# A change to a kernel

A Trainium2 kernel in raw Bass. Each change is traced through the code before it is run; then its result is given, and at the end why.

## The inputs

From the reference program:

~~~python
kernel_name = 'mk_decoder_postln_d2_seqx_r4_f9ab96'
~~~

The reference program's inputs, by name, type and shape:

~~~text
x: float32 [32, 256, 256]
ctx_1024: float32 [32, 256, 256]
mask_BxS2_bf1: bool [32, 256]
L0_attn_Wq: float32 [256, 1024]
L0_attn_bq: float32 [1024]
L0_attn_Wk: float32 [256, 1024]
L0_attn_bk: float32 [1024]
L0_attn_Wv: float32 [256, 1024]
L0_attn_bv: float32 [1024]
L0_attn_Wo: float32 [1024, 256]
L0_attn_bo: float32 [256]
L0_xattn_igate_w: float32 [8, 768]
L0_xattn_igate_b: float32 [8]
L0_xattn_fgate_w: float32 [8, 768]
L0_xattn_fgate_b: float32 [8]
L0_xattn_out_w: float32 [256]
L0_ffn_w_gate: float32 [1024, 256]
L0_ffn_w_up: float32 [1024, 256]
L0_ffn_w_down: float32 [256, 1024]
L1_attn_norm_w: float32 [256]
L1_attn_norm_b: float32 [256]
L1_attn_in_w: float32 [256, 1024]
L1_attn_in_b: float32 [1024]
L1_attn_conv_w: float32 [512, 4]
L1_attn_conv_b: float32 [512]
L1_attn_bc_w: float32 [512, 32]
L1_attn_bc_b: float32 [32]
L1_attn_dtr_w: float32 [512, 16]
L1_attn_dtr_b: float32 [16]
L1_attn_dt_w: float32 [16, 512]
L1_attn_dt_b: float32 [512]
L1_attn_out_w: float32 [512, 256]
L1_attn_out_b: float32 [256]
L1_xattn_Wq: float32 [256, 256]
L1_xattn_bq: float32 [256]
L1_xattn_Wkv: float32 [256, 512]
L1_xattn_bkv: float32 [512]
L1_xattn_Wp: float32 [256, 256]
L1_xattn_bp: float32 [256]
L1_ffn_weight: float32 [256, 256]
~~~

## The kernel

This version passes the check below. Parts that the changes do not touch are left out, as marked.

~~~python
from contextlib import ExitStack
import numpy as np
import concourse.bass as bass
from concourse import mybir
B, S, D = 32, 256, 256
P = 128
TB, KC = S // P, D // P
SLOTS = 2
TURNS = B // SLOTS
AH, AD = 16, 64
POOL = 4
INNER = AH * AD
# ... lines 13 to 18 stand in the diff
NS = 16
TAPS = 4
DT_MIN, DT_MAX = 0.001, 0.1
DECAY_SPAN = 68.0
XH, XD = 16, 16
QPIECES, KPIECES = (0, 0, 1, 0, 2, 1), (0, 1, 0, 2, 0, 1)
SK = len(QPIECES) * XD + 1
HB = P // XD
EPS = 1e-5
MAGIC = 1.5 * 2.0 ** 23
NEG = -2.0 ** 100
LNS = 7
ARENA = 11536
K_DVE = 207
def constants():
    f = np.float32
    tok = np.arange(S).reshape(TB, P).T
    ident = np.eye(P, dtype=f)
    pool = np.zeros((P, TB, POOL), f)
    pool[:, :, 0] = tok == 0
    for c in range(1, POOL):
        pool[:, :, c] = ((tok > 64 * (c - 1)) & (tok <= 64 * c)) / 64.0
# ... lines 41 to 47 stand in the diff
    row = 0
    for n in range(NS):
        rate = float(f(DT_MAX)) * (n + 1)
        for tokens in np.array_split(np.arange(S), int(np.ceil(rate * S / DECAY_SPAN))):
# ... lines 52 to 56 left out
            if len(after):
                decu[row, tokens], decc[row, after] = np.exp(rate * (tokens - end)), np.exp(rate * (end - after))
                rep[[n, NS + n], [0, 1], row] = 1.0
                row += 1
# ... lines 61 to 67 stand in the diff
    ALU, ACT, AX = mybir.AluOpType, mybir.ActivationFunctionType, mybir.AxisListType
    MUL, ADD, SUB, MAX, MIN = ALU.mult, ALU.add, ALU.subtract, ALU.max, ALU.min
    V, T, G, A = nc.vector, nc.tensor, nc.gpsimd, nc.scalar
# ... lines 71 to 74 left out
    with ctx:
        ctx.enter_context(nc.allow_non_contiguous_dma(reason="small vectors of the prologue"))
        def sb(name, shape, dt=f32):
            return ctx.enter_context(nc.sbuf_tensor(name, shape, dt))
        def sem(name):
            return ctx.enter_context(nc.semaphore(name))
        PS = ctx.enter_context(nc.psum_tensor("PS", [P, 8, 512], f32))
        ident = sb("ident", [P, P])
        identb = sb("identb", [P, P], bf16)
        amask = sb("amask", [P, TB * HC])
# ... lines 85 to 90 stand in the diff
        mhalf = sb("mhalf", [P, 16])
        ones8 = sb("ones8", [MH, S])
# ... lines 93 to 96 left out
        hw_b = sb("hw_b", [P, D])
# ... lines 98 to 150 left out
        with ExitStack() as early:
            def tmp(name, shape, dt=f32):
                return early.enter_context(nc.sbuf_tensor(name, shape, dt))
# ... lines 154 to 194 left out
            def _(sp):
                sp.wait_ge(tiles_set, 1)
                def load(dst, src):
                    loads[0] += 1
                    sp.dma_start(dst, src).then_inc(w_loaded, 16)
# ... lines 200 to 209 left out
                for t, n in ((bqT, "L0_attn_bq"), (bkT, "L0_attn_bk"), (bvT, "L0_attn_bv"), (inb, "L1_attn_in_b"),
                             (cb, "L1_attn_conv_b"), (dtb, "L1_attn_dt_b")):
                    load(t[:], a[n].rearrange("(k p) -> p k", p=P))
# ... lines 213 to 218 stand in the diff
                             (hw_b, "L0_xattn_out_w")):
                    load(t[:], row(n))
                load(bv_b[:], row("L1_xattn_bkv", D))
# ... lines 222 to 340 left out
            def _(act):
# ... lines 342 to 370 left out
                for r in range(IC):
                    act.wait_ge(vals_made, r + 1)
                    at = 1 + 2 * (r % 2)
                    A.activation(valsT[:, 2 * r:2 * r + 2, :], PS[:, at:at + 2, 0:D], ACT.Copy).then_inc(vals_kept, 1)
                for n in range(3):
                    for half in range(2):
                        act.wait_ge(tern_turned, 2 * n + half + 1)
                        at = 2048 * (1 + half)
# ... lines 379 to 386 left out
            def _(dve):
                count = [0]
                def link(ins):
                    count[0] += 1
                    ins.then_inc(pro_dve, 1)
                    dve.wait_ge(pro_dve, count[0])
# ... lines 393 to 414 left out
                for n in range(3):
                    dve.wait_ge(raw_loaded, 16 * (n + 1))
                    V.tensor_reduce(wsum[:, n:n + 1], wraw[:], axis=AX.X, op=ADD,
                                    apply_absolute_value=True).then_inc(mean_summed, 1)
# ... lines 419 to 425 left out
                    V.tensor_tensor(wtb[:], wt1, wraw[:], SUB).then_inc(tern_made, 1)
                    dve.wait_ge(tern_made, n + 1)
        def pair(name, shape, dt=f32):
            return [sb(f"{name}{s}", shape, dt) for s in range(SLOTS)]
        xin = pair("xin", [P, TB, D])
# ... lines 431 to 441 stand in the diff
        stats = pair("stats", [P, TB, 6])
        mv = pair("mv", [P, TB, 2])
        rstd = pair("rstd", [P, TB])
        small = pair("small", [P, 8, TB])
        arena = [sb(f"arena{s}", [P, ARENA]) for s in range(SLOTS)]
        def carve(s, at, *dims):
            n = int(np.prod(dims))
            flat = arena[s][:, at:at + n]
            if len(dims) == 1:
                return flat
            names = " ".join("abcd"[:len(dims)])
            return flat.rearrange(f"p ({names}) -> p {names}", **dict(zip("abcd", dims)))
# ... lines 454 to 457 left out
        FA = [carve(s, 256, S) for s in range(SLOTS)]
        LF = [carve(s, 512, S) for s in range(SLOTS)]
# ... lines 460 to 475 stand in the diff
        TH = [carve(s, 1024, FI) for s in range(SLOTS)]
        P2 = [carve(s, 2048, TB, FI) for s in range(SLOTS)]
# ... lines 478 to 495 left out
        def half(s, at, n):
            return carve(s, at, n // 2).bitcast(bf16)
        QK = [carve(s, 0, 2, KC * S) for s in range(SLOTS)]
        QKH = [half(s, 1024, 2 * KC * S).rearrange("p (o n) -> p o n", o=2) for s in range(SLOTS)]
        QKR = [carve(s, 1536, 2, KC * S) for s in range(SLOTS)]
        QKM = [half(s, 2560, 2 * KC * S).rearrange("p (o n) -> p o n", o=2) for s in range(SLOTS)]
# ... lines 502 to 514 stand in the diff
            return [sem(n) for n in names]
        x_in = [sem(f"x_in{s}") for s in range(SLOTS)]
# ... lines 517 to 556 stand in the diff
            eng.wait_ge(what, i * SLOTS + (s + 1))
        def nth(eng, what, i, per_turn, n):
            eng.wait_ge(what, i * per_turn + n)
        def settled(eng):
            eng.sem_inc(passed, 1)
# ... lines 562 to 572 left out
        XLOADS, CLOADS = 4 * 16, 2 * 16
# ... lines 574 to 611 left out
        def _(g):
            with g.Fori(0, TURNS) as i:
                def pow_half(s, k):
                    nth(g, ln_var, i, LNS * SLOTS, SLOTS * k + s + 1)
                    G.tensor_tensor(rstd[s][:], rstd[s][:], mhalf[:, 0:TB], ALU.pow).then_inc(ln_rstd, 1)
# ... lines 617 to 619 left out
                    last.then_inc(x_added, 1)
                for s in PAIR:
# ... lines 622 to 646 stand in the diff
                    pow_half(s, 2)
                for s in PAIR:
# ... lines 649 to 657 left out
                with g.If(branch(g, i)):
                    for s in PAIR:
# ... lines 660 to 662 left out
                        G.affine_select(out=diag, in_=diag, compare_op=ALU.is_ge, fill=0.0, base=0,
                                        pattern=[[0, 2], [1, P]], channel_multiplier=-1).then_inc(ss_masked, 1)
# ... lines 665 to 671 left out
                for s in PAIR:
                    g.wait_ge(c_in[s], i * CLOADS + CLOADS)
# ... lines 674 to 678 left out
                    G.tensor_scalar(STK[s][1][SK - 1:SK], mrow[s][:].unsqueeze(1).broadcast_to([1, XH, S]),
                                    -NEG, NEG, MUL, ADD).then_inc(mask_placed, 1)
                once(g, mask_placed, i, SLOTS - 1)
                for s in PAIR:
                    pow_half(s, 5)
                for s in PAIR:
# ... lines 685 to 691 stand in the diff
                    count[0] += 1
                    ins.then_inc(act_chain, 1)
                    act.wait_ge(act_chain, i * K_ACT + count[0])
                def keep(dst, ps, made, kept, s, n=1):
                    once(act, made, i, s)
                    A.activation(dst, ps, ACT.Copy).then_inc(kept, 1)
# ... lines 698 to 703 left out
                for s in PAIR:
                    once(act, sc_less_max, i, s)
                    A.activation(SC[s], SC[s], ACT.Exp).then_inc(sc_exp, 1)
# ... lines 707 to 710 left out
                for s in PAIR:
# ... lines 712 to 714 left out
                    A.activation(LF[s][0:MH], FA[s][0:MH], ACT.Ln, bias=1.0).then_inc(logsig, 1)
                for s in PAIR:
                    once(act, gm_turned, i, s)
                    ps = bank(s, 1)[:, 256:256 + 4 * MH].rearrange("p (g t h) -> p g t h", g=2, t=TB)
                    A.activation(GT[s], ps, ACT.Copy)
                    A.activation(EM[s], ps[:, 1], ACT.Exp, scale=-1.0).then_inc(em_made, 1)
                for s in PAIR:
                    once(act, em_made, i, s)
                    for r in range(4):
                        nth(act, rm_cast, i, 4 * SLOTS, 4 * s + r + 1)
                        for u in range(2):
                            h = 2 * r + u
                            ps = bank(s, 2 + r % 2)[:, u * S:(u + 1) * S]
                            A.activation(DC[s][:, h, 0:S], ps, ACT.Exp, scale=-1.0, bias=GT[s][:, 0, 0, h:h + 1])
# ... lines 729 to 734 stand in the diff
                                 ACT.Copy).then_inc(q_kept, 1)
                for tb in range(TB):
                    for s in PAIR:
                        nth(act, gu_made, i, TB * SLOTS, SLOTS * tb + s + 1)
                        A.activation(TH[s], bank(s, 0, 2), ACT.Tanh, scale=small[s][:, 2, tb:tb + 1]).then_inc(th_made, 1)
                for s in PAIR:
                    once(act, p2_scaled, i, s)
                    for tb in range(TB):
                        last = A.activation(P2[s][:, tb, :], P2[s][:, tb, :], ACT.Copy, bias=MAGIC,
                                            scale=small[s][:, 5, tb:tb + 1])
                    last.then_inc(p2_shifted, 1)
                for tb in range(TB):
                    for s in PAIR:
                        nth(act, r_turned, i, TB * SLOTS, SLOTS * tb + s + 1)
                        A.activation(RT16[s][:, :, tb * P:(tb + 1) * P],
                                     bank(s, tb).bitcast(bf16).rearrange("p (q n) -> p q n", q=FC),
                                     ACT.Copy).then_inc(r_kept, 1)
                for s in PAIR:
                    once(act, n_turned, i, s)
                    for kc in range(KC):
                        last = A.activation(xT[s][:, kc, :], bank(s, 0)[:, kc * S:(kc + 1) * S], ACT.Identity,
                                            scale=nwb[:, 0, kc:kc + 1], bias=nwb[:, 1, kc:kc + 1])
# ... lines 757 to 787 left out
                with act.Else():
                    for s in PAIR:
                        once(act, dt_made, i, s)
                        for n in range(NS):
                            if n >= 2:
                                nth(act, yc_made, i, NS * SLOTS, NS * s + n - 1)
                            A.activation(AB[s][n % 2][:, :, 1:], DT[s][:, :, 1:], ACT.Exp,
                                         scale=-float(n + 1)).then_inc(ab_made, 1)
# ... lines 796 to 806 left out
                def stack(s, r):
                    o, pair_ = divmod(r, XH // 2)
                    nth(act, placed, i, XH * SLOTS, XH * s + r + 1)
                    rows = SK - o
                    dst = STK[s][o][0:rows, 2 * pair_:2 * pair_ + 2, :].rearrange("p h n -> p (h n)")
                    if o == 0:
                        A.activation(dst, bank(s, r % 4)[0:rows], ACT.Identity, bias=maskrow[0:rows]).then_inc(stacked, 1)
                    else:
                        A.activation(dst, bank(s, r % 4)[0:rows], ACT.Copy).then_inc(stacked, 1)
                def weights(s, h):
# ... lines 817 to 819 left out
                    A.activation(PT[s][h % 2], bank(s, h % 2).rearrange("p (t n) -> p t n", t=TB), ACT.Exp,
                                 scale=XD ** -0.5).then_inc(pt_made, 1)
# ... lines 822 to 824 left out
                for s in PAIR:
                    once(act, mx_turned, i, s)
# ... lines 827 to 832 stand in the diff
                    keep(xT[s][:], turned(s), x5_turned, x5_kept, s)
                assert count[0] == K_ACT, count[0]
        @block.tensor
        def _(pe):
            with pe.Fori(0, TURNS) as i:
# ... lines 838 to 843 left out
                def product(dst, lhs, rhs, n):
                    for k in range(n):
                        last = T.matmul(dst, lhs(k), rhs(k), start=(k == 0), stop=(k == n - 1))
                    return last
                def toks(tb):
                    return slice(tb * P, (tb + 1) * P)
                for s in PAIR:
                    pe.wait_ge(x_in[s], i * XLOADS + XLOADS)
                    turn(s, xin[s], x_turned)
                    pe.wait_ge(c_in[s], i * CLOADS + CLOADS)
                    turn(s, cin[s], c_turned, 2)
                for s in PAIR:
                    once(pe, x_kept, i, s)
                    for tb in range(TB):
                        dst = bank(s, 1)[:, tb * HC:(tb + 1) * HC]
# ... lines 859 to 868 left out
                for s in PAIR:
# ... lines 870 to 873 left out
                    last.then_inc(att_out, 1)
# ... lines 875 to 877 left out
                for s in PAIR:
                    once(pe, x1_kept, i, s)
                    once(pe, c_kept, i, s)
                    dst = bank(s, 1)[0:64, 0:S]
# ... lines 882 to 886 left out
                for s in PAIR:
                    once(pe, gm_made, i, s)
                    settled(pe)
                    for g2 in range(2):
                        for tb in range(TB):
                            at = 256 + (2 * g2 + tb) * MH
# ... lines 893 to 913 stand in the diff
                    nth(pe, decay_made, i, 4 * SLOTS, 4 * s + 4)
# ... lines 915 to 927 stand in the diff
                    for kc in range(KC):
                        for tb in range(TB):
                            last = T.transpose(b16[:, kc * S + tb * P:kc * S + (tb + 1) * P],
                                               QB16[s][:, tb, kc * P:(kc + 1) * P], identb[:])
                    last.then_inc(q_turned, 1)
                for tb in range(TB):
                    for s in PAIR:
# ... lines 935 to 942 left out
                        last.then_inc(gu_made, 1)
                for tb in range(TB):
                    for s in PAIR:
# ... lines 946 to 949 left out
                        last.then_inc(r_turned, 1)
# ... lines 951 to 1067 left out
                def scores_of(s, h):
# ... lines 1069 to 1076 left out
                    last.then_inc(s_made, 1)
                def turn_maxima(s):
# ... lines 1079 to 1081 left out
                    last.then_inc(mx_turned, 1)
                def shifted(s, h):
# ... lines 1084 to 1087 left out
                    for sb_ in range(TB):
                        dst = bank(s, h % 2)[:, sb_ * S:(sb_ + 1) * S]
                        T.matmul(dst, STK[s][1][0:SK, h, toks(sb_)], STK[s][0][0:SK, h, :], start=True, stop=False)
                        last = T.matmul(dst, maxput[:, h:h + 1].broadcast_to([P, P]), MT3[s], start=False, stop=True)
# ... lines 1092 to 1101 stand in the diff
                    stacks(1, r)
                    scores_of(0, r)
# ... lines 1104 to 1110 left out
                turn_maxima(1)
                for h in range(XH):
# ... lines 1113 to 1119 stand in the diff
                for s in PAIR:
                    once(pe, ao_kept, i, s)
# ... lines 1122 to 1124 left out
                    last.then_inc(xproj_made, 1)
# ... lines 1126 to 1132 left out
                                       lambda k: sgT[:, k, :], KC)
                    last.then_inc(y_made, 1)
# ... lines 1135 to 1142 stand in the diff
                    count[0] += 1
                    ins.then_inc(dve_chain, 1)
                    dve.wait_ge(dve_chain, i * K_DVE + count[0])
                def ln_stats(s, src):
# ... lines 1147 to 1153 left out
                    V.tensor_scalar(rstd[s][:], mv[s][:, :, 1], EPS, None, ADD).then_inc(ln_var, 1)
# ... lines 1155 to 1167 left out
                for s in PAIR:
# ... lines 1169 to 1172 left out
                    V.tensor_tensor(SC[s].rearrange("p t h c -> p (t h) c"), SC[s].rearrange("p t h c -> p (t h) c"),
                                    AM[s].rearrange("p t h -> p (t h)").unsqueeze(2).broadcast_to([P, TB * AH, POOL]),
                                    SUB).then_inc(sc_less_max, 1)
                for s in PAIR:
                    once(dve, sc_exp, i, s)
                    link(V.tensor_reduce(AM[s], SC[s], axis=AX.X, op=ADD))
                    link(V.reciprocal(AM[s], AM[s]))
                    V.tensor_tensor(SC[s].rearrange("p t h c -> p (t h) c"), SC[s].rearrange("p t h c -> p (t h) c"),
# ... lines 1181 to 1186 stand in the diff
                for s in PAIR:
                    ln_apply(s, R[s], X[s], 0, x1_ready)
# ... lines 1189 to 1192 left out
                for s in PAIR:
                    once(dve, logsig, i, s)
                    link(V.scalar_tensor_tensor(LF[s][0:MH], FX[s][0:MH], 0.0, LF[s][0:MH], MIN, SUB))
                    link(V.tensor_tensor_scan(CS[s][0:MH], ones8[:], LF[s][0:MH], 0.0, MUL, ADD))
# ... lines 1197 to 1238 stand in the diff
                for s in PAIR:
                    sm = small[s]
# ... lines 1241 to 1249 left out
                    V.tensor_scalar(QB16[s], QF[s], -MAGIC, 127.0, ADD, MIN).then_inc(q_made, 1)
                for tb in range(TB):
                    for s in PAIR:
# ... lines 1253 to 1255 left out
                        V.tensor_tensor(P2[s][:, tb, :], TH[s], bank(s, 2, 2), MUL).then_inc(gu_used, 1)
                        nth(dve, gu_used, i, TB * SLOTS, SLOTS * tb + s + 1)
                        link(V.tensor_reduce(sm[:, 4, tb:tb + 1], P2[s][:, tb, :], axis=AX.X, op=MAX,
                                             apply_absolute_value=True))
# ... lines 1260 to 1337 left out
                with dve.Else():
# ... lines 1339 to 1341 left out
                    for s in PAIR:
                        once(dve, pads_set, i, s)
                        for n in range(NS):
                            ps = bank(s, 2 + n % 2)
# ... lines 1346 to 1353 left out
                            V.tensor_tensor(YC[s][n % 2], HS[s], ps[:, S:].unsqueeze(1).broadcast_to([P, CB, S]), MUL)\
                             .then_inc(yc_made, 1)
                    for s in PAIR:
                        nth(dve, y_summed, i, NS * SLOTS, NS * (s + 1))
                        V.tensor_tensor(XA[s].rearrange("p c n -> p (c n)"), bank(s, 0, 2),
                                        ZG[s].rearrange("p c n -> p (c n)"), MUL).then_inc(g_made, 1)
# ... lines 1360 to 1366 left out
                def split(s, o):
                    nth(dve, qk_high, i, 2 * SLOTS, 2 * s + o + 1)
                    link(V.tensor_tensor(QKR[s][:, o], QK[s][:, o], QKH[s][:, o], SUB))
                    link(V.tensor_copy(QKM[s][:, o], QKR[s][:, o]))
                    V.tensor_tensor(QKL[s][:, o], QKR[s][:, o], QKM[s][:, o], SUB).then_inc(qk_split, 1)
# ... lines 1372 to 1378 stand in the diff
                                               bv_b[:].rearrange("p (h d) -> p h d", d=XD), ADD)
                    last.then_inc(vx_made, 1)
                    split(s, 1)
                for s in PAIR:
                    for h in range(XH):
                        nth(dve, s_made, i, XH * SLOTS, XH * s + h + 1)
                        V.tensor_reduce(MX[s][:, :, h], bank(s, h % 4).rearrange("p (t n) -> p t n", t=TB), axis=AX.X,
                                        op=MAX, negate=True).then_inc(mx_made, 1)
# ... lines 1387 to 1397 stand in the diff
                                               OR[s][:, tb].unsqueeze(2).broadcast_to([P, XH, XD]), MUL)
                    last.then_inc(ao_made, 1)
# ... lines 1400 to 1429 left out
~~~

## The check

Each version is built for the chip and then run in the instruction-level simulator with its race detector on. The run must end, and the outputs must be finite and agree with the reference within bounds. A version can fail by a data race, a semaphore race, a deadlock, NaN or inf, wrong values, a read of memory that it has not written, or a refusal by the build. The simulator fills memory that was never written with NaN and refuses most reads of bytes that still belong to an earlier tile.

## Change 1, to the kernel above

~~~diff
--- before.py
+++ after.py
@@ -13,6 +13,7 @@
 IC = INNER // P
 HC = AH * POOL
 MH, MD = 8, 32
+MC = P // MD
 FI = 1024
 FC = FI // P
 CH, CB = 512, 4
@@ -41,7 +42,8 @@
     seen = 64 * np.arange(POOL)[None, None, None, :] <= tok[:, :, None, None]
     amask = np.where(np.broadcast_to(seen, (P, TB, AH, POOL)), 0.0, NEG).astype(f)
     maxput = np.zeros((P, XH), f)
-    maxput[np.arange(3 * XH), np.arange(3 * XH) % XH] = 1.0
+    for part in range(3):
+        maxput[32 * part + np.arange(XH), np.arange(XH)] = 1.0
     maskrow = np.zeros((P, 1), f)
     maskrow[SK - 1] = 1.0
     decu, decc, rep = np.zeros((P, S)), np.zeros((P, S)), np.zeros((2 * NS, 2, P))
@@ -61,7 +63,7 @@
     assert row <= P
     decu *= float(f(DT_MAX))
     return {"c_ident": ident, "c_pool": pool.reshape(P, -1), "c_amask": amask.reshape(P, -1),
-            "c_maxput": maxput, "c_maskrow": maskrow, "c_dec": np.hstack([decu, decc]).astype(f),
+            "c_headrows": np.kron(np.eye(MC), np.ones((MD, 1))).astype(f), "c_maxput": maxput, "c_maskrow": maskrow, "c_dec": np.hstack([decu, decc]).astype(f),
             "c_rep": rep.reshape(2 * NS, 2 * P).astype(f)}
 def build(nc, a, out):
     f32, bf16 = mybir.dt.float32, mybir.dt.bfloat16
@@ -85,6 +87,7 @@
         place = sb("place", [P, 2, 3, HB, SK + 1], bf16)
         maxput = sb("maxput", [P, XH], bf16)
         maskrow = sb("maskrow", [P, 1])
+        headrows = sb("headrows", [P, MC])
         onesrow = sb("onesrow", [1, P])
         onesm = sb("onesm", [P, P])
         chmean = sb("chmean", [P, NS])
@@ -213,6 +216,7 @@
                 load(amask[:], a["c_amask"])
                 load(maxput32[:], a["c_maxput"])
                 load(maskrow[:], a["c_maskrow"])
+                load(headrows[:], a["c_headrows"])
                 load(dec[:], a["c_dec"])
                 load(rep[:], a["c_rep"])
                 for t, n in ((bo_b, "L0_attn_bo"), (ob_b, "L1_attn_out_b"), (bp_b, "L1_xattn_bp"),
@@ -431,11 +435,13 @@
         cin = pair("cin", [P, TB, D])
         mrow = pair("mrow", [1, S], mybir.dt.uint8)
         MX3 = pair("MX3", [P, TB, P], bf16)
+        RM3 = pair("RM3", [P, S], bf16)
         keys = pair("keys", [P, KC, HC])
         kbias = pair("kbias", [1, HC])
         vals = pair("vals", [HC, D])
         xT = pair("xT", [P, KC, S])
         cT = pair("cT", [P, KC, S])
+        cTh = pair("cTh", [P, MH, S])
         X = pair("X", [P, TB, D])
         XB = pair("XB", [P, TB, D])
         R = pair("R", [P, TB, D])
@@ -460,16 +466,20 @@
         CS = [carve(s, 768, S) for s in range(SLOTS)]
         GM = [carve(s, 1024, 2, S) for s in range(SLOTS)]
         RM = [carve(s, 1536, S) for s in range(SLOTS)]
+        RR = [carve(s, 11104, S) for s in range(SLOTS)]
+        RN = [carve(s, 11360, S // 2).bitcast(bf16) for s in range(SLOTS)]
+        VM = [carve(s, 11488, TB, MH) for s in range(SLOTS)]
         GT = [carve(s, 1792, 2, TB, MH) for s in range(SLOTS)]
         EM = [carve(s, 1824, TB, MH) for s in range(SLOTS)]
         NR = [carve(s, 1840, TB, MH) for s in range(SLOTS)]
         HM = [carve(s, 1856, TB * MH) for s in range(SLOTS)]
         HV = [carve(s, 1872, TB * MH) for s in range(SLOTS)]
-        VA = [carve(s, 1888, TB, MH, MD + 1) for s in range(SLOTS)]
-        HH = [carve(s, 2416, TB, MH, MD) for s in range(SLOTS)]
-        HQ = [carve(s, 2928, TB, MH, MD) for s in range(SLOTS)]
-        DC = [carve(s, 3440, MH, 384) for s in range(SLOTS)]
-        CC = [carve(s, 6512, MH, 384) for s in range(SLOTS)]
+        VA = [carve(s, 1888, TB, MH, 2 * MD) for s in range(SLOTS)]
+        HH = [carve(s, 2912, TB, MH, MD) for s in range(SLOTS)]
+        HQ = [carve(s, 3424, TB, MH, MD) for s in range(SLOTS)]
+        OM = [carve(s, 10080, MH // 2, S) for s in range(SLOTS)]
+        DC = [carve(s, 3936, MH, 384) for s in range(SLOTS)]
+        CC = [carve(s, 7008, MH, 384) for s in range(SLOTS)]
         QF = [carve(s, 0, TB, D) for s in range(SLOTS)]
         QB16 = [carve(s, 512, 256).bitcast(bf16).rearrange("p (t n) -> p t n", t=TB) for s in range(SLOTS)]
         QT16 = [carve(s, 768, 256).bitcast(bf16).rearrange("p (k n) -> p k n", k=KC) for s in range(SLOTS)]
@@ -502,13 +512,14 @@
         QKL = [half(s, 3072, 2 * KC * S).rearrange("p (o n) -> p o n", o=2) for s in range(SLOTS)]
         STK = [[half(s, 3584 + 2048 * o, XH * S).rearrange("p (h n) -> p h n", h=XH) for o in range(2)]
                for s in range(SLOTS)]
-        VX = [carve(s, 7680, TB, XH, XD + 1) for s in range(SLOTS)]
-        MX = [carve(s, 8224, TB, XH) for s in range(SLOTS)]
-        MXR = [carve(s, 8256, TB, XH) for s in range(SLOTS)]
-        MT3 = [half(s, 8288, S) for s in range(SLOTS)]
-        PT = [[carve(s, 8416 + 512 * k, TB, S) for k in range(2)] for s in range(SLOTS)]
-        OR = [carve(s, 9440, TB, XH) for s in range(SLOTS)]
-        AO = [carve(s, 9472, TB, XH, XD) for s in range(SLOTS)]
+        VX = [carve(s, 7680, TB, XH, 2 * XD) for s in range(SLOTS)]
+        MX = [carve(s, 8704, TB, XH) for s in range(SLOTS)]
+        MXR = [carve(s, 8736, TB, XH) for s in range(SLOTS)]
+        MT3 = [half(s, 8768, S) for s in range(SLOTS)]
+        PT = [[carve(s, 8896 + 512 * k, TB, S) for k in range(2)] for s in range(SLOTS)]
+        OT = [carve(s, 0, XH // 4, S) for s in range(SLOTS)]
+        OR = [carve(s, 9920, TB, XH) for s in range(SLOTS)]
+        AO = [carve(s, 9952, TB, XH, XD) for s in range(SLOTS)]
         def bank(s, k, n=1):
             return PS[:, 4 * s + k, :] if n == 1 else PS[:, 4 * s + k:4 * s + k + n, :].rearrange("p b n -> p (b n)")
         def sems(*names):
@@ -517,40 +528,42 @@
         c_in = [sem(f"c_in{s}") for s in range(SLOTS)]
         y_out = [sem(f"y_out{s}") for s in range(SLOTS)]
         (x_turned, x_kept, c_turned, c_kept, sc_made, sc_less_max, sc_exp, att_made, att_turned, att_kept,
-         att_out, att_res) = sems("x_turned", "x_kept", "c_turned", "c_kept", "sc_made", "sc_less_max", "sc_exp",
-                                  "att_made", "att_turned", "att_kept", "att_out", "att_res")
+         att_out) = sems("x_turned", "x_kept", "c_turned", "c_kept", "sc_made", "sc_less_max", "sc_exp",
+                                  "att_made", "att_turned", "att_kept", "att_out")
         ln_var, ln_rstd = sems("ln_var", "ln_rstd")
         x_added = sem("x_added")
         (va_made, x1_ready, x1_turned, x1_kept, gates_made, fx_made, logsig, gm_made, gm_turned, em_made, rm_cast,
-         decay_made, decay_masked, qk_made, cc_made, pv_made, hv_made, hr_made, ml_res) = sems(
+         decay_made, decay_masked, qk_made, cc_made, pv_made, hv_made, hr_made) = sems(
             "va_made", "x1_ready", "x1_turned", "x1_kept", "gates_made", "fx_made", "logsig", "gm_made", "gm_turned",
             "em_made", "rm_cast", "decay_made", "decay_masked", "qk_made", "cc_made", "pv_made", "hv_made",
-            "hr_made", "ml_res")
+            "hr_made")
         (q_made, q_turned, q_kept, gu_made, th_made, gu_used, p2_scaled, p2_shifted, r_made, r_turned, r_kept,
-         ff_out, ff_res) = sems("q_made", "q_turned", "q_kept", "gu_made", "th_made", "gu_used", "p2_scaled",
-                                "p2_shifted", "r_made", "r_turned", "r_kept", "ff_out", "ff_res")
+         ff_out) = sems("q_made", "q_turned", "q_kept", "gu_made", "th_made", "gu_used", "p2_scaled",
+                                "p2_shifted", "r_made", "r_turned", "r_kept", "ff_out")
         (n_made, n_turned, n_kept, xb_made, xp_kept, z_made, z_half, z_tanh, xc_made, xc_tanh, xa_made, bcd_made,
          bcd_kept, dt_raw, dt_low, dt_soft, dt_made, dtm_made, u_made, bc_cast, ab_made, yc_made, y_summed, g_made,
-         mo_made, mo_res) = sems(
+         mo_made) = sems(
             "n_made", "n_turned", "n_kept", "xb_made", "xp_kept", "z_made", "z_half", "z_tanh", "xc_made", "xc_tanh",
             "xa_made", "bcd_made", "bcd_kept", "dt_raw", "dt_low", "dt_soft", "dt_made", "dtm_made", "u_made",
-            "bc_cast", "ab_made", "yc_made", "y_summed", "g_made", "mo_made", "mo_res")
+            "bc_cast", "ab_made", "yc_made", "y_summed", "g_made", "mo_made")
         (x4_ready, x4_turned, x4_kept, qk_proj, qk_high, qk_split, v_made, vx_made, mask_placed, placed, stacked,
-         s_made, mx_made, mx3_made, mx_turned, mt_kept, st_made, pt_made, xo_made, ao_made, ao_turned, ao_kept,
+         s_made, mx_made, mx3_made, mx_turned, mt_kept, st_made, pt_made, xo_made, xo_kept, xo_turned, ao_made, ao_turned, ao_kept,
          xproj_made) = sems(
             "x4_ready", "x4_turned", "x4_kept", "qk_proj", "qk_high", "qk_split", "v_made", "vx_made",
             "mask_placed", "placed", "stacked", "s_made", "mx_made", "mx3_made", "mx_turned", "mt_kept", "st_made",
-            "pt_made", "xo_made", "ao_made", "ao_turned", "ao_kept", "xproj_made")
+            "pt_made", "xo_made", "xo_kept", "xo_turned", "ao_made", "ao_turned", "ao_kept", "xproj_made")
         x5_ready, x5_turned, x5_kept, y_made, y_ready = sems("x5_ready", "x5_turned", "x5_kept", "y_made", "y_ready")
         pads_set = sem("pads_set")
-        mx3_clear = sem("mx3_clear")
+        rm_split, vm_made, hsq_made, sum_read = sems("rm_split", "vm_made", "hsq_made", "sum_read")
+        ch_made, pv_kept, pv_turned = sems("ch_made", "pv_kept", "pv_turned")
+        zeros_set = sem("zeros_set")
         passed = sem("passed")
         at_clip = sb("at_clip", [1, 1], mybir.dt.int32)
         least_made, least_turned, flag_made = sems("least_made", "least_turned", "flag_made")
         (rep_made, uc_made, ss_made, ss_kept, ss_masked, xa_turned, xa_kept, yf_made) = sems(
             "rep_made", "uc_made", "ss_made", "ss_kept", "ss_masked", "xa_turned", "xa_kept", "yf_made")
         x3_ready = sem("x3_ready")
-        dve_chain, act_chain, pool_chain = sem("dve_chain"), sem("act_chain"), sem("pool_chain")
+        dve_chain, act_chain = sem("dve_chain"), sem("act_chain")
         Y = pair("Y", [P, TB, D])
         PAIR = range(SLOTS)
         def once(eng, what, i, s):
@@ -622,25 +635,31 @@
                     g.wait_ge(x_in[s], i * XLOADS + XLOADS)
                     add_bias(s, xin, bo_b)
                 for s in PAIR:
-                    g.wait_ge(c_in[s], i * CLOADS + CLOADS)
+                    pow_half(s, 0)
+                for s in PAIR:
+                    once(g, c_kept, i, s)
+                    for kc in range(KC):
+                        last = G.tensor_tensor(cTh[s][:, MC * kc:MC * (kc + 1), :], cT[s][:, kc, :].unsqueeze(1)
+                                               .broadcast_to([P, MC, S]), headrows[:].unsqueeze(2)
+                                               .broadcast_to([P, MC, S]), MUL)
+                    last.then_inc(ch_made, 1)
+                for s in PAIR:
+                    once(g, vm_made, i, s)
                     settled(g)
-                    G.memset(VA[s][:, :, :, MD:MD + 1], 1.0)
-                    for tb in range(TB):
-                        last = G.tensor_copy(VA[s][:, tb, :, 0:MD], cin[s][:, tb, :].rearrange("p (h d) -> p h d", d=MD))
+                    G.memset(VA[s][:, :, :, MD:], 1.0)
+                    for tb in range(TB):
+                        last = G.tensor_tensor(VA[s][:, tb, :, 0:MD], cin[s][:, tb, :].rearrange("p (h d) -> p h d", d=MD),
+                                               VM[s][:, tb].unsqueeze(2).broadcast_to([P, MH, MD]), ADD)
                     last.then_inc(va_made, 1)
                 for s in PAIR:
-                    pow_half(s, 0)
-                for s in PAIR:
-                    nth(g, decay_made, i, 4 * SLOTS, 4 * (s + 1))
-                    settled(g)
-                    for at in (0, 256):
-                        last = G.affine_select(out=DC[s][:, :, at:at + P], in_=DC[s][:, :, at:at + P],
-                                               compare_op=ALU.is_ge, fill=0.0, base=0,
-                                               pattern=[[0, MH], [1, P]], channel_multiplier=-1)
-                    last.then_inc(decay_masked, 1)
-                for s in PAIR:
-                    once(g, hv_made, i, s)
-                    G.tensor_tensor(HV[s], HV[s], mhalf[:], ALU.pow).then_inc(hr_made, 1)
+                    for r in range(4):
+                        nth(g, decay_made, i, 4 * SLOTS, 4 * s + r + 1)
+                        settled(g)
+                        for at in (0, 256):
+                            two = DC[s][:, 2 * r:2 * r + 2, at:at + P]
+                            last = G.affine_select(out=two, in_=two, compare_op=ALU.is_ge, fill=0.0, base=0,
+                                                   pattern=[[0, 2], [1, P]], channel_multiplier=-1)
+                        last.then_inc(decay_masked, 1)
                 for s in PAIR:
                     pow_half(s, 1)
                 for s in PAIR:
@@ -685,7 +704,7 @@
                     pow_half(s, 6)
         @block.scalar
         def _(act):
-            K_ACT = 2 * SLOTS
+            K_ACT = 3 * SLOTS
             with act.Fori(0, TURNS) as i:
                 count = [0]
                 def link(ins):
@@ -729,6 +748,18 @@
                             last = A.activation(DC[s][:, h, S:S + P], ps[:, P:S], ACT.Exp, scale=-1.0,
                                                 bias=GT[s][:, 0, 1, h:h + 1])
                         last.then_inc(decay_made, 1)
+                for s in PAIR:
+                    once(act, pv_made, i, s)
+                    A.activation(OM[s].rearrange("p q n -> p (q n)"), bank(s, 2, 2), ACT.Copy).then_inc(pv_kept, 1)
+                for s in PAIR:
+                    once(act, pv_turned, i, s)
+                    once(act, sum_read, i, s)
+                    A.activation(HQ[s], PS[:, 4 * s:4 * s + 2, :].rearrange("p t (h d) -> p t h d", h=MH)[:, :, :, 0:MD],
+                                 ACT.Square).then_inc(hsq_made, 1)
+                for s in PAIR:
+                    once(act, hv_made, i, s)
+                    link(A.activation(HV[s], HV[s], ACT.Ln))
+                    A.activation(HV[s], HV[s], ACT.Exp, scale=-0.5).then_inc(hr_made, 1)
                 for s in PAIR:
                     once(act, q_turned, i, s)
                     A.activation(QT16[s], bank(s, 0).bitcast(bf16)[:, 0:KC * S].rearrange("p (k n) -> p k n", k=KC),
@@ -827,6 +858,8 @@
                     A.activation(MT3[s], bank(s, 0).bitcast(bf16)[:, 0:S], ACT.Copy).then_inc(mt_kept, 1)
                     for h in range(XH):
                         weights(s, h)
+                    nth(act, xo_made, i, XH * SLOTS, XH * (s + 1))
+                    A.activation(OT[s].rearrange("p q n -> p (q n)"), bank(s, 2, 2), ACT.Copy).then_inc(xo_kept, 1)
                 for s in PAIR:
                     keep(xT[s][:], turned(s), ao_turned, ao_kept, s)
                 for s in PAIR:
@@ -893,21 +926,23 @@
                             last = T.transpose(bank(s, 1)[:, at:at + MH], GM[s][0:MH, g2, toks(tb)], ident[0:MH, 0:MH])
                     last.then_inc(gm_turned, 1)
                 for s in PAIR:
+                    once(pe, rm_split, i, s)
                     for r in range(4):
                         if r >= 2:
                             nth(pe, decay_made, i, 4 * SLOTS, 4 * s + r - 1)
                         for u in range(2):
-                            last = T.matmul(bank(s, 2 + r % 2)[:, u * S:(u + 1) * S], ident[0:MH, 2 * r + u:2 * r + u + 1].broadcast_to([MH, P]),
-                                            RM[s][0:MH], start=True, stop=True)
+                            last = T.matmul(bank(s, 2 + r % 2)[:, u * S:(u + 1) * S], maxput[:, 2 * r + u:2 * r + u + 1].broadcast_to([P, P]),
+                                            RM3[s][:], start=True, stop=True)
                         last.then_inc(rm_cast, 1)
                 for s in PAIR:
                     once(pe, em_made, i, s)
+                    once(pe, ch_made, i, s)
                     def scores(h):
-                        rows, kc = slice(MD * (h % 4), MD * (h % 4) + MD), h // 4
+                        kc = h // MC
                         if h >= 2:
                             nth(pe, cc_made, i, MH * SLOTS, MH * s + h - 1)
-                        T.matmul(bank(s, h % 2)[:, 0:S], cT[s][rows, kc, 0:P], xT[s][rows, kc, :], start=True, stop=True)
-                        T.matmul(bank(s, h % 2)[:, S:S + P], cT[s][rows, kc, P:S], xT[s][rows, kc, P:S],
+                        T.matmul(bank(s, h % 2)[:, 0:S], cTh[s][:, h, 0:P], xT[s][:, kc, :], start=True, stop=True)
+                        T.matmul(bank(s, h % 2)[:, S:S + P], cTh[s][:, h, P:S], xT[s][:, kc, P:S],
                                  start=True, stop=True).then_inc(qk_made, 1)
                     scores(0)
                     scores(1)
@@ -915,13 +950,18 @@
                     once(pe, va_made, i, s)
                     for h in range(MH):
                         nth(pe, cc_made, i, MH * SLOTS, MH * s + h + 1)
-                        at = slice(h * (MD + 1), (h + 1) * (MD + 1))
-                        T.matmul(bank(s, 2)[:, at], CC[s][:, h, 0:P], VA[s][:, 0, h, :], start=True, stop=True)
-                        T.matmul(bank(s, 3)[:, at], CC[s][:, h, P:S], VA[s][:, 0, h, :], start=True, stop=False)
-                        last = T.matmul(bank(s, 3)[:, at], CC[s][:, h, S:S + P], VA[s][:, 1, h, :], start=False, stop=True)
+                        dst = bank(s, 2, 2)[2 * MD * (h % 2):2 * MD * (h % 2 + 1), S * (h // 2):S * (h // 2 + 1)]
+                        T.matmul(dst, VA[s][:, 0, h, :], CC[s][:, h, 0:S], start=True, stop=False)
+                        last = T.matmul(dst[:, P:S], VA[s][:, 1, h, :], CC[s][:, h, S:S + P], start=False, stop=True)
                         if h + 2 < MH:
                             scores(h + 2)
                     last.then_inc(pv_made, 1)
+                for s in PAIR:
+                    once(pe, pv_kept, i, s)
+                    for tb in range(TB):
+                        for q in range(MH // 2):
+                            last = T.transpose(bank(s, tb)[:, q * P:(q + 1) * P], OM[s][:, q, toks(tb)], ident[:])
+                    last.then_inc(pv_turned, 1)
                 for s in PAIR:
                     once(pe, q_made, i, s)
                     b16 = bank(s, 0).bitcast(bf16)
@@ -1092,10 +1132,15 @@
                     last.then_inc(st_made, 1)
                 def weighted(s, h):
                     nth(pe, pt_made, i, XH * SLOTS, XH * s + h + 1)
-                    for tb in range(TB):
-                        last = product(bank(s, 2 + tb)[:, h * (XD + 1):(h + 1) * (XD + 1)],
-                                       lambda k: PT[s][h % 2][:, k, toks(tb)], lambda k: VX[s][:, k, h, :], TB)
-                    last.then_inc(xo_made, 1)
+                    q, j = divmod(h, 4)
+                    product(bank(s, 2, 2)[32 * j:32 * j + 32, q * S:(q + 1) * S], lambda k: VX[s][:, k, h, :],
+                            lambda k: PT[s][h % 2][:, k, :], TB).then_inc(xo_made, 1)
+                def turn_heads(s):
+                    once(pe, xo_kept, i, s)
+                    for tb in range(TB):
+                        for q in range(XH // 4):
+                            last = T.transpose(bank(s, tb)[:, q * P:(q + 1) * P], OT[s][:, q, toks(tb)], ident[:])
+                    last.then_inc(xo_turned, 1)
                 for r in range(XH):
                     stacks(0, r)
                 for r in range(XH):
@@ -1113,7 +1158,10 @@
                     shifted(1, h)
                     if h:
                         weighted(1, h - 1)
+                    if h == 2:
+                        turn_heads(0)
                 weighted(1, XH - 1)
+                turn_heads(1)
                 for s in PAIR:
                     once(pe, ao_made, i, s)
                     turn(s, AO[s].rearrange("p t h d -> p t (h d)"), ao_turned)
@@ -1135,8 +1183,9 @@
         @block.vector
         def _(dve):
             for s in PAIR:
-                V.memset(MX3[s][:], 0.0).then_inc(mx3_clear, 1)
-            dve.wait_ge(mx3_clear, SLOTS)
+                V.memset(RM3[s][:], 0.0)
+                V.memset(MX3[s][:], 0.0).then_inc(zeros_set, 1)
+            dve.wait_ge(zeros_set, SLOTS)
             with dve.Fori(0, TURNS) as i:
                 count = [0]
                 def link(ins):
@@ -1181,6 +1230,10 @@
                                     AM[s].rearrange("p t h -> p (t h)").unsqueeze(2).broadcast_to([P, TB * AH, POOL]),
                                     MUL).then_inc(att_made, 1)
                 for s in PAIR:
+                    dve.wait_ge(c_in[s], i * CLOADS + CLOADS)
+                    link(V.tensor_reduce(VM[s], cin[s][:].rearrange("p t (h d) -> p t h d", d=MD), axis=AX.X, op=ADD))
+                    V.tensor_scalar(VM[s], VM[s], -1.0 / MD, None, MUL).then_inc(vm_made, 1)
+                for s in PAIR:
                     once(dve, att_out, i, s)
                     nth(dve, x_added, i, 3 * SLOTS, s + 1)
                     residual(s, bank(s, 3), XB, 0)
@@ -1197,42 +1250,42 @@
                     link(V.scalar_tensor_tensor(GM[s][0:MH, 0], bank(s, 1)[0:MH, 0:S], igb[:], CS[s][0:MH], ADD, SUB))
                     link(V.tensor_tensor_scan(RM[s][0:MH], GM[s][0:MH, 0], GM[s][0:MH, 0], -3e38, MAX, MAX))
                     V.tensor_tensor(GM[s][0:MH, 1], CS[s][0:MH], RM[s][0:MH], ADD).then_inc(gm_made, 1)
-                for s in PAIR:
-                    once(dve, decay_masked, i, s)
+                    link(V.tensor_copy(RM3[s][0:MH], RM[s][0:MH]))
+                    link(V.tensor_tensor(RR[s][0:MH], RM[s][0:MH], RM3[s][0:MH], SUB))
+                    link(V.tensor_copy(RN[s][0:MH], RR[s][0:MH]))
+                    V.tensor_copy(RM3[s][32:32 + MH], RN[s][0:MH])
+                    V.tensor_tensor(RM3[s][64:64 + MH], RR[s][0:MH], RN[s][0:MH], SUB).then_inc(rm_split, 1)
+                for s in PAIR:
                     for h in range(MH):
+                        nth(dve, decay_masked, i, 4 * SLOTS, 4 * s + h // 2 + 1)
                         nth(dve, qk_made, i, MH * SLOTS, MH * s + h + 1)
                         V.scalar_tensor_tensor(CC[s][:, h, :], bank(s, h % 2)[:, 0:384], MD ** -0.5, DC[s][:, h, :],
                                                MUL, MUL).then_inc(cc_made, 1)
                 for s in PAIR:
-                    once(dve, pv_made, i, s)
+                    once(dve, pv_turned, i, s)
                     once(dve, em_made, i, s)
-                    ps = PS[:, 4 * s + 2:4 * s + 4, 0:MH * (MD + 1)].rearrange("p t (h d) -> p t h d", h=MH)
-                    link(V.tensor_reduce(NR[s], ps[:, :, :, MD:MD + 1], axis=AX.X, op=MAX, apply_absolute_value=True))
+                    ps = PS[:, 4 * s:4 * s + 2, :].rearrange("p t (h d) -> p t h d", h=MH)
+                    V.tensor_reduce(NR[s], ps[:, :, :, MD:MD + 1], axis=AX.X, op=MAX,
+                                    apply_absolute_value=True).then_inc(sum_read, 1)
+                    once(dve, sum_read, i, s)
                     link(V.tensor_tensor(NR[s], NR[s], EM[s], MAX))
                     link(V.tensor_scalar(NR[s], NR[s], 1e-6, None, ADD))
                     link(V.reciprocal(NR[s], NR[s]))
-                    for tb in range(TB):
-                        last = V.tensor_tensor(HH[s][:, tb], ps[:, tb, :, 0:MD],
-                                               NR[s][:, tb].unsqueeze(2).broadcast_to([P, MH, MD]), MUL)
-                    link(last)
-                    hh = HH[s].rearrange("p t h d -> p (t h) d")
-                    hq = HQ[s].rearrange("p t h d -> p (t h) d")
-                    link(V.tensor_reduce(HM[s], hh, axis=AX.X, op=ADD))
-                    link(V.tensor_scalar(HM[s], HM[s], 1.0 / MD, None, MUL))
-                    link(V.tensor_tensor(hh, hh, HM[s].unsqueeze(2).broadcast_to([P, TB * MH, MD]), SUB))
-                    link(V.tensor_tensor(hq, hh, hh, MUL))
-                    link(V.tensor_reduce(HV[s], hq, axis=AX.X, op=ADD))
-                    link(V.tensor_scalar(HV[s], HV[s], 1.0 / MD, EPS, MUL, ADD))
-                    V.tensor_copy(HM[s], HV[s]).then_inc(hv_made, 1)
+                    once(dve, hsq_made, i, s)
+                    link(V.tensor_reduce(HV[s], HQ[s].rearrange("p t h d -> p (t h) d"), axis=AX.X, op=ADD))
+                    nr = NR[s].rearrange("p t h -> p (t h)")
+                    link(V.tensor_tensor(HM[s], nr, nr, MUL))
+                    link(V.tensor_tensor(HV[s], HV[s], HM[s], MUL))
+                    V.tensor_scalar(HV[s], HV[s], 1.0 / MD, EPS, MUL, ADD).then_inc(hv_made, 1)
                 for s in PAIR:
                     once(dve, hr_made, i, s)
-                    hh = HH[s].rearrange("p t h d -> p (t h) d")
-                    link(V.tensor_tensor(hh, hh, HV[s].unsqueeze(2).broadcast_to([P, TB * MH, MD]), MUL))
-                    for tb in range(TB):
-                        flat = HH[s][:, tb].rearrange("p h d -> p (h d)")
-                        last = V.tensor_tensor(flat, flat, hw_b[:], MUL)
-                    link(last)
-                    link(V.tensor_tensor(R[s][:], HH[s].rearrange("p t h d -> p t (h d)"), X[s][:], ADD))
+                    link(V.tensor_tensor(HM[s], NR[s].rearrange("p t h -> p (t h)"), HV[s], MUL))
+                    ps = PS[:, 4 * s:4 * s + 2, :].rearrange("p t (h d) -> p t h d", h=MH)
+                    link(V.tensor_tensor(HH[s], ps[:, :, :, 0:MD], HM[s].rearrange("p (t h) -> p t h", t=TB).unsqueeze(3)
+                                         .broadcast_to([P, TB, MH, MD]), MUL))
+                    flat = HH[s].rearrange("p t h d -> p t (h d)")
+                    link(V.tensor_tensor(flat, flat, hw_b[:].unsqueeze(1).broadcast_to([P, TB, D]), MUL))
+                    link(V.tensor_tensor(R[s][:], flat, X[s][:], ADD))
                     ln_stats(s, R[s])
                 for s in PAIR:
                     ln_apply(s, R[s], X[s], 1)
@@ -1372,7 +1425,7 @@
                 for s in PAIR:
                     split(s, 0)
                     once(dve, v_made, i, s)
-                    V.memset(VX[s][:, :, :, XD:XD + 1], 1.0)
+                    V.memset(VX[s][:, :, :, XD:], 1.0)
                     for sb_ in range(TB):
                         last = V.tensor_tensor(VX[s][:, sb_, :, 0:XD],
                                                bank(s, 2)[:, sb_ * D:(sb_ + 1) * D].rearrange("p (h d) -> p h d", d=XD),
@@ -1387,11 +1440,11 @@
                     nth(dve, mx_made, i, XH * SLOTS, XH * (s + 1))
                     link(V.tensor_copy(MX3[s][:, :, 0:XH], MX[s]))
                     link(V.tensor_tensor(MXR[s], MX[s], MX3[s][:, :, 0:XH], SUB))
-                    link(V.tensor_copy(MX3[s][:, :, XH:2 * XH], MXR[s]))
-                    V.tensor_tensor(MX3[s][:, :, 2 * XH:3 * XH], MXR[s], MX3[s][:, :, XH:2 * XH], SUB).then_inc(mx3_made, 1)
-                for s in PAIR:
-                    nth(dve, xo_made, i, XH * SLOTS, XH * (s + 1))
-                    ps = PS[:, 4 * s + 2:4 * s + 4, 0:XH * (XD + 1)].rearrange("p t (h d) -> p t h d", h=XH)
+                    link(V.tensor_copy(MX3[s][:, :, 32:32 + XH], MXR[s]))
+                    V.tensor_tensor(MX3[s][:, :, 64:64 + XH], MXR[s], MX3[s][:, :, 32:32 + XH], SUB).then_inc(mx3_made, 1)
+                for s in PAIR:
+                    once(dve, xo_turned, i, s)
+                    ps = PS[:, 4 * s:4 * s + 2, :].rearrange("p t (h d) -> p t h d", h=XH)
                     link(V.reciprocal(OR[s], ps[:, :, :, XD]))
                     for tb in range(TB):
                         last = V.tensor_tensor(AO[s][:, tb], ps[:, tb, :, 0:XD],
~~~

### Trace

1. Hunks in order.
- MC=4. `maxput` rows become 32·part+h. `c_headrows` [128,4] is added, with a `headrows` tile and its load.
- `RM3` (bf16 [P,256]) and `cTh` ([P,8,256]) are new pairs. RR, RN, VM and OM join the arena; HH, HQ, DC, CC move; VA is 64 wide per head.
- Last stage: VX is 32 wide, MX..AO move, OT sits at 0.
- Semaphores: att_res, ml_res, ff_res, mo_res, mx3_clear and pool_chain go; rm_split, vm_made, hsq_made, sum_read, ch_made, pv_kept, pv_turned, zeros_set, xo_kept and xo_turned come.
- Pool: pow_half 0 moves up, cTh is made, VA is centred, masking goes by head pair, the HV pow goes.
- Scalar: K_ACT=6, plus OM copy, Square, Ln/Exp and OT copy.
- PE: bf16 row-maximum broadcast, full-row scores, PV and weighted products transposed, then turned back in banks 0 and 1.
- Vector: VM, RM3 split, new normalisation, MX3 columns at 32 and 64.

2. Arena. VA 1888+1024=2912; HH to 3424; HQ to 3936; DC to 7008; CC to 10080; OM to 11104; RR to 11360; RN to 11488; VM to 11504, under ARENA=11536. Last stage: VX 7680+1024=8704, MX to 8736, MXR to 8768, MT3 to 8896, PT to 9920, OR to 9952, AO to 10464. Nothing simultaneous overlaps except OT on QK. New SBUF outside the arena is 16 KiB of cTh, 1 KiB of RM3 and 16 bytes; many tiles are left out, so no total can be formed.

3. Chain counts: does `K_DVE = 207` survive? Per slot: VM +1, RM3 split +3, first normalisation block 11 to 6, second 3 to 4. The net is 1+3−5+1=0. Scalar gains `link(A.activation(HV[s], HV[s], ACT.Ln))` per slot, so 2·SLOTS becomes 3·SLOTS. Both constants agree. Semaphores grow by four net.

4. RM3. Rows outside 0:8, 32:40, 64:72 come from the opening memset, waited through `dve.wait_ge(zeros_set, SLOTS)`; RM3's memset precedes MX3's on the same FIFO. RN and RR are linked before use. The copy to partitions 32:40 has no increment, but the next Vector instruction carries rm_split, and the Trainium skill's PSUM page calls the Vector queue strict FIFO. Both SBUF inputs of each subtraction start at partition 0, so the quadrant hang described on the VectorE page does not arise. Column h of maxput has ones at h, 32+h, 64+h, so the product sums three bf16 parts, about 24 bits. PE waits `once(pe, rm_split, i, s)`. The next turn's rewrite follows Vector's waits on decay_masked, which descend from rm_cast. Sound.

5. cTh. headrows[p,m]=1 where p//32=m, so slot 4·kc+m holds head h's rows of cT[kc] and zeros elsewhere; contraction over 128 rows with xT[kc] gives the old score. Pool waits c_kept and PE waits ch_made. Pool already reads bo_b, loaded after headrows; the printed w_loaded wait is left out. Next-turn writes follow pow_half 0, whose ln_var comes after Vector consumed every qk_made.

6. Pool order: a cycle? pow_half 0 needs Vector's first statistics, which need att_out and x_added. VM is issued before those and waits only c_in. Then ch_made, VA (vm_made), masks. Vector's CC loop waits decay_masked 4s+h//2+1: 1 for h=0,1; 4 for h=6,7; 8 at the end of slot 1. Pool gives four per slot. No loop forms.

7. Could PV for h=0 overwrite bank 2 while Scalar still reads round r=2 there, now that CC starts after the first mask? The retained `nth(pe, decay_made, i, 4 * SLOTS, 4 * s + 4)` stands ahead of PV, closing that.

8. PV groups. h=0 writes partitions 0:64, columns 0:256 of bank 2; h=1 partitions 64:128; h=7 the upper half, columns 768:1024, in bank 3. Each group starts over 256 columns and accumulates 128:256 before the next `start=True` in those quadrants. Later starts clear bits, not data. All 128 partitions × 1024 are filled, so OM is fully defined. Turning gives column q·128+64·(h%2)+d = 64h+d, matching `h=MH`.

9. Banks 0 and 1 after turning. PE has waited every cc_made, so Vector's score reads are over. Vector reads the sum column, then `.then_inc(sum_read, 1)`; Scalar's Square waits pv_turned and sum_read; Vector waits hsq_made before HH. Reads by two engines never coincide in a bank. q_turned rewrites bank 0 only after q_made.

10. Mathematics. VA holds v minus its head mean, so the weighted output is centred. Variance is Σps²·NR²/32+EPS; exp(−0.5·ln) is its inverse root; HM=NR·HV, then hw_b and X. The ones columns were 1 and remain 1. Finite, since EPS bounds Ln. HH's tensor_tensor has three free dimensions, which fits the three 3-D patterns given for that layout, with one PSUM input.

11. Last stage. h=15: q=3, j=3, partitions 96:128, columns 768:1024; each group finishes before the next start in its quadrant. Turned column is 32h+d, matching h=16, d=32. OT overwrites QK after qk_split led through placed and stacked. MX3 columns match maxput.

12. Does turn_heads(0) at h=2 deadlock? xo_kept for slot 0 needs 16 xo_made. Slot 0's loop is in left-out lines, but the printed slot-1 loop issues no weighted(0, ·), so they precede it. Scalar then copies OT and goes to slot 1's MT3. Banks 0 and 1 were drained before pt_made 15. xo_made still counts one per head.

13. Cross-turn: cin's reload should follow va_made, which follows VM's read; the load lines are left out.

14. No fault was found. The riskiest new access is the shared reading of banks 0 and 1, closed by `once(act, sum_read, i, s)` and `once(dve, hsq_made, i, s)`. What remains is the unseen SBUF total. The forecast is that it passes.

Verdict before the run: it passes the check (chance of passing: 79 in 100).

### Result

The version passed the check.

## Why change 1 passed

A near version failed with a data race:

~~~text
PsumBankConflict: PSUM bank conflict (core 0): DVE READ(PS) and the earlier Activation READ(PS) both use PSUM bank 0, partitions 0-31, and nothing orders them: the earlier instruction is Activation instruction #137 and engine DVE is only synchronized with Activation instructions through #135.
Prior Instruction I-1168 : ACT Activation wait:S[pv_turned]>=R[Activation_tmp_1051] out=[dt.float32@arena0_set+3424:[[11536, 128], [1, 512]]] in=[dt.float32@PS_set:[[4096, 128], [64, 16], [1, 32]], 0, 1, 0] func=ActivationFunctionType.Square  update:S[hsq_made]++1
[cut]
~~~

From that version to this one:

~~~diff
--- before.py
+++ after.py
@@ -31,5 +31,5 @@
 LNS = 7
 ARENA = 11536
-K_DVE = 209
+K_DVE = 207
 def constants():
     f = np.float32
@@ -555,5 +555,5 @@
         x5_ready, x5_turned, x5_kept, y_made, y_ready = sems("x5_ready", "x5_turned", "x5_kept", "y_made", "y_ready")
         pads_set = sem("pads_set")
-        rm_split, vm_made, hsq_made = sems("rm_split", "vm_made", "hsq_made")
+        rm_split, vm_made, hsq_made, sum_read = sems("rm_split", "vm_made", "hsq_made", "sum_read")
         ch_made, pv_kept, pv_turned = sems("ch_made", "pv_kept", "pv_turned")
         zeros_set = sem("zeros_set")
@@ -754,4 +754,5 @@
                 for s in PAIR:
                     once(act, pv_turned, i, s)
+                    once(act, sum_read, i, s)
                     A.activation(HQ[s], PS[:, 4 * s:4 * s + 2, :].rearrange("p t (h d) -> p t h d", h=MH)[:, :, :, 0:MD],
                                  ACT.Square).then_inc(hsq_made, 1)
@@ -1265,5 +1266,7 @@
                     once(dve, em_made, i, s)
                     ps = PS[:, 4 * s:4 * s + 2, :].rearrange("p t (h d) -> p t h d", h=MH)
-                    link(V.tensor_reduce(NR[s], ps[:, :, :, MD:MD + 1], axis=AX.X, op=MAX, apply_absolute_value=True))
+                    V.tensor_reduce(NR[s], ps[:, :, :, MD:MD + 1], axis=AX.X, op=MAX,
+                                    apply_absolute_value=True).then_inc(sum_read, 1)
+                    once(dve, sum_read, i, s)
                     link(V.tensor_tensor(NR[s], NR[s], EM[s], MAX))
                     link(V.tensor_scalar(NR[s], NR[s], 1e-6, None, ADD))
~~~

After `pv_turned`, Vector's `V.tensor_reduce(NR[s], ...)` reads the row sums from banks 0 and 1 of the slot, and Scalar's `ACT.Square` reads the heads from the same banks. Both wait on the PE semaphore, and that alone does not separate them.

The line that keeps it right is `once(act, sum_read, i, s)`. The reduction carries `.then_inc(sum_read, 1)`, so Square starts only after Vector's read has completed. The later Vector read into `HH` is covered from the other side by `once(dve, hsq_made, i, s)`.

The near version has neither the `sum_read` increment nor Scalar's wait on it. Its message names a DVE READ and Activation instruction #137, I-1168, the Square waiting only on `pv_turned`, in bank 0, partitions 0-31. DVE was synchronized only through Activation #135. The DVE instruction is cut from the message; it is the reduction, because PE waits for every `cc_made` before `pv_turned`, so the score reads are over, and the `HH` read and all later ones sit behind `hsq_made`.

The deciding rule is in the message and in the Trainium skill's PSUM page: two engines may not access one bank and quadrant at once, reads against reads included, even in disjoint columns. That page measured such read pairs as errors on trn2; this kernel on a chip is not run.

The trace in hindsight. The forecast was right. Step 9 decided it, by ordering the shared reads of banks 0 and 1 through `sum_read` and `hsq_made`; step 14 named that access as the riskiest.

Step 12, if its 15 is a count and not head 15, is false in "Banks 0 and 1 were drained before pt_made 15": bank 1 is last read for h=15, whose `pt_made` is the sixteenth. The wait for 16 `xo_made` still covers it.

The counts in step 3 hold: Vector nets 1+3−5+1=0, Scalar is 6, and semaphores are +10−6=4.

Left-out lines carried the SBUF total (step 2), the `w_loaded` wait (step 5), slot 0's weighted calls (step 12) and the cin reload (step 13). The pass settles the last three for the simulator only.

To carry over. When a change lets Scalar and Vector both read one PSUM bank and quadrant after the same PE semaphore, check that a further semaphore orders the two reads, since disjoint columns and read-only access do not make them safe.
